# Adapted linear layers, then grouped-query attention over a paged key-value cache

A Trainium2 kernel in raw Bass, and a series of changes to it. Each change is traced through the code, then its result is given.

The kernel first runs three linear layers, two of them with low-rank parts, over 8 batches, keeps each sum in `y` and stores the transposed result, split into high and low float32r parts, in `xt_dram`. It then walks 64 units, one per key head and batch: the PE projects queries, keys and values, scores the queries against the gathered and the new keys and multiplies the turned probabilities by the values. GpSimd gathers cache rows and computes the low parts of the weights, ScalarE makes copies and exponentials, the Vector engine rotates, masks, reduces and transposes, and SP loads inputs and the later weight chunks and stores the output. Weight chunks arrive in `w_raw` and are split into `w_hi` and `w_lo`: nine by GpSimd ahead of its unit steps, then one in each of units 0 to 54. Every order between engines comes from counting semaphores with explicit waits.

## The inputs

The reference program's inputs, by name, type and shape:

~~~text
x: float32 [8, 128, 512]
itok_B_0_23: int32 [8]
itok_B_0_15: int32 [8]
itok_B_3_7: int32 [8]
itok_Bx16_0_63: int32 [8, 16]
itok_B_207_1644: int32 [8]
L0_cond_W: float32 [512, 512]
L0_cond_b: float32 [512]
L0_cond_lora_As: float32 [32, 512, 16]
L0_cond_lora_Bs: float32 [32, 16, 512]
L1_cond_weight: float32 [16, 512, 512]
L2_cond_A: float32 [8, 512, 16]
L2_cond_B: float32 [8, 16, 512]
L3_cond_Wq: float32 [4096, 512]
L3_cond_Wk: float32 [1024, 512]
L3_cond_Wv: float32 [1024, 512]
L3_cond_Wo: float32 [512, 4096]
L3_cond_q_norm_w: float32 [128]
L3_cond_k_norm_w: float32 [128]
L3_cond_k_cache: float32 [64, 32, 8, 128]
L3_cond_v_cache: float32 [64, 32, 8, 128]
~~~

## The kernel

This version passes the check below. Parts that the changes do not touch are left out, as marked.

~~~python
from contextlib import ExitStack
import numpy as np
import concourse.bass as bass
from concourse import mybir
ALU = mybir.AluOpType
ACT = mybir.ActivationFunctionType
F32 = mybir.dt.float32
F32R = mybir.dt.float32r
I32 = mybir.dt.int32
P = 128
B = 8
HID = 512
KT = HID // P
RANK = 16
SLOTS0, SLOTS1, SLOTS2 = 32, 16, 8
HQ, HK, D = 32, 8, 128
GROUP = HQ // HK
PAGES, PSIZE, NPP = 64, 32, 16
CACHE = NPP * PSIZE
CCH = CACHE // P
CH = CCH + 1
KEYS = CACHE + P
ROWS_PER_PAGE = PSIZE // CCH
UNITS = HK * B
WQKV = GROUP * D + 2 * D
WCOLS = KT * WQKV + GROUP * HID
WCH = WCOLS // B
AHEAD = B + 1
BLOCK = 32
NB = P // BLOCK
THETA = 10000.0
EPS = 1e-06
SCALE = 1.0 / float(np.sqrt(D))
LORA_SCALE = 2.0
NEG = -1e30
TWO_PI = 2.0 * np.pi
TURN_A = 6.28125
TURN_B = float(np.float32(np.round((TWO_PI - TURN_A) * 2.0**21) / 2.0**21))
TURN_C = float(TWO_PI - TURN_A - TURN_B)
ROUND_MAGIC = 1.5 * 2.0**23
PI_BELOW = float(np.nextafter(np.float32(np.pi), np.float32(0.0)))
def build(nc, x, x_t, ids0, ids1, ids2, table, lens, w0_t, bias0, lora_a, lora_b, w1_t, w2_b, w2_a,
          w_qkvo, q_norm, k_norm, k_rows, v_rows, inv_freq, row_in_table, ident_in, out):
    ctx = ExitStack()
    with ctx:
        def sem(name):
            return ctx.enter_context(nc.semaphore(name))
        def sb(name, shape, dt=F32, scope=ctx):
            return scope.enter_context(nc.sbuf_tensor(name, shape, dt))
        def pb(name, shape, scope=ctx):
            return scope.enter_context(nc.psum_tensor(name, shape, F32))
        w_hi = sb("w_hi", [P, 2, WCOLS], F32R)
        w_lo = sb("w_lo", [P, 2, WCOLS], F32R)
        w_raw = sb("w_raw", [P, 2, WCH])
        y = sb("y", [P, B, HID])
        cos_q = sb("cos_q", [P, B, D])
# ... lines 57 to 59 left out
        ident = sb("ident", [P, P])
        pos = sb("pos", [P, CACHE])
        len_f = sb("len_f", [P, B])
        row_id = sb("row_id", [P, UNITS], I32)
        neg_half = sb("neg_half", [P, GROUP + 1])
        x_s = sb("x_s", [P, 2, HID], F32R)
        k_raw = sb("k_raw", [P, CCH * D])
        v_raw = sb("v_raw", [P, CCH * D])
        k_row = sb("k_row", [P, 1], I32)
        v_row = sb("v_row", [P, 1], I32)
        xt_dram = nc.dram_tensor("xt_split", [B, P, 2, HID], F32).ap()
        w_raw_in = sem("w_raw_in")
        w_split = sem("w_split")
        w_rounded = sem("w_rounded")
        x_s_in, k_in, v_in = sem("x_s_in"), sem("k_in"), sem("v_in")
        k_row_set, v_row_set, row_id_set = sem("k_row_set"), sem("v_row_set"), sem("row_id_set")
        tables_in = sem("tables_in")
        def w_home(chunk):
            return ((chunk >> 3) & 1) * WCOLS + (chunk & 7) * WCH
        w_hi_flat = w_hi[:, :, :].rearrange("p s c -> p (s c)")
        w_lo_flat = w_lo[:, :, :].rearrange("p s c -> p (s c)")
        def weight_high(copy, chunk, raw):
            return copy(w_hi_flat[:, bass.ds(w_home(chunk), WCH)], raw)
        def weight_low(chunk, raw):
            hi = w_hi_flat[:, bass.ds(w_home(chunk), WCH)]
            lo = w_lo_flat[:, bass.ds(w_home(chunk), WCH)]
            return nc.gpsimd.tensor_tensor(lo, raw, hi.bitcast(F32), ALU.subtract)
        with ExitStack() as p1:
            def slot(s):
                return s % 2
            def turns_of_slot(i, s):
                return i + s // 2 + 1
            w0_hi = sb("w0_hi", [P, KT, HID], F32R, scope=p1)
            w0_lo = sb("w0_lo", [P, KT, HID], F32R, scope=p1)
            w0_raw = y[:, B - KT:, :]
            w1 = sb("w1", [P, 2, KT, HID], scope=p1)
            xb = sb("xb", [P, 2, HID], scope=p1)
# ... lines 97 to 136 left out
            def psem(name):
                return ctx.enter_context(nc.semaphore(name))
# ... lines 139 to 153 left out
            def one(t, at):
                return t[bass.ds(at, 1)].rearrange("a p k r -> p (a k) r") if len(t.shape) == 4 else t[bass.ds(at, 1)].rearrange("a p c -> (a p) c")
        with ExitStack() as p2:
# ... lines 157 to 187 left out
            def psem(name):
                return ctx.enter_context(nc.semaphore(name))
# ... lines 190 to 203 left out
            MIDDLE = KEYS - (512 - P)
            CUTS = ((KEYS - MIDDLE, KEYS), (0, KEYS - MIDDLE)), ((0, MIDDLE), (MIDDLE, KEYS))
            def keys_of(kt, u, lo, hi):
                return kt[:, bass.ds((u & 1) * KEYS + lo, hi - lo)]
            PAIR = 2 * P
            RUN = CH * GROUP * BLOCK
            def place_block(issuer, n, a, j):
                issuer.dma_start(prob_t[j * BLOCK:(j + 1) * BLOCK, bass.ds((n & 1) * NB * RUN + a * RUN, RUN)],
                                 blocks[a * BLOCK:(a + 1) * BLOCK, j, :, :, :].rearrange("p c h q -> p (c h q)")).then_inc(pt_in[j], 16)
            def turned_probs(u, c, pair):
                half = prob_t[:, bass.ds((u & 1) * NB * RUN, NB * RUN)]
                return half.rearrange("p (a c h q) -> p h a c q", a=NB, c=CH, h=GROUP)[:, 2 * pair:2 * pair + 2, :, c, :]
            def next_value(u):
                return v_next[:, bass.ds((u & 1) * D, D)]
            def score_slot(h):
                return P + (h % 2) * KEYS
            with nc.Block() as block:
                @block.sync
                def _(sp):
# ... lines 223 to 265 left out
                    def layers(i, s, input_next=True, weights_next=True, first=False, start=False):
                        if input_next:
                            first_input(i, s + 2)
                        if weights_next:
                            second_weights(i, s + 1, first=start)
                        third_adapter(i, s, first=first)
                    layers(0, 0, first=True, start=True)
                    layers(0, 1, first=True)
                    with sp.Fori(1, B // 2 - 1) as i:
                        layers(i, 0)
                        layers(i, 1)
                    layers(B // 2 - 1, 0, input_next=False)
                    layers(B // 2 - 1, 1, input_next=False, weights_next=False)
                    sp.wait_ge(xt_stored, 16)
                    sp.dma_start(x_s[:, :, :].bitcast(F32), xt_dram[0:1, :, :, :].rearrange("a p s c -> p (a s) c")).then_inc(x_s_in, 16)
                    def next_input(u):
                        sp.wait_ge(kv_proj, u)
                        sp.nop(nofuse=True)
                        sp.dma_start(x_s[:, :, :].bitcast(F32), xt_dram[bass.ds(u & 7, 1), :, :, :].rearrange("a p s c -> p (a s) c")).then_inc(x_s_in, 16)
                    def next_weights(n):
                        sp.wait_ge(w_split, n + AHEAD)
                        sp.nop(nofuse=True)
                        sp.dma_start(w_raw[:, 0, :], w_qkvo[bass.ds(n + AHEAD, 1), :, :].rearrange("a p c -> p (a c)")).then_inc(w_raw_in, 16)
                    def place_blocks(n, first=False):
                        sp.wait_ge(blocks_turned, GROUP * (n + 1))
                        sp.nop(nofuse=True)
                        if not first:
                            sp.wait_ge(pv_done, 2 * (n - 1))
                            sp.nop(nofuse=True)
                        for a in range(NB - 1):
                            for j in range(NB):
                                place_block(sp, n, a, j)
                    def store_out(u):
                        sp.wait_ge(y_added, u + 1)
                        sp.nop(nofuse=True)
                        sp.dma_start(out[bass.ds(u & 7, 1), :, :].rearrange("a p c -> p (a c)"),
                                     y[:, bass.ds(u & 7, 1), :].rearrange("p a c -> p (a c)")).then_inc(out_in, 16)
                    def step(n, inputs, weights, finished, first=False):
                        if inputs:
                            next_input(n + 2)
                        if weights:
                            next_weights(n + 1)
                        place_blocks(n, first)
                        if finished:
                            store_out(n - 2)
# ... lines 311 to 315 left out
                    step(1, True, True, False, first=True)
                    with sp.Fori(2, UNITS - AHEAD - 1) as n:
                        step(n, True, True, False)
                    with sp.Fori(UNITS - AHEAD - 1, UNITS - B + 2) as n:
# ... lines 320 to 328 left out
                def _(pool):
                    steps = [0]
                    def step(ins):
                        steps[0] += 1
                        ins.then_inc(pool_step, 1)
                        pool.wait_ge(pool_step, steps[0])
# ... lines 335 to 363 left out
                    nc.gpsimd.tensor_copy(wk_signed[:, 0:D // 2], wk_row[:, 0:D // 2])
                    nc.gpsimd.tensor_scalar(wk_signed[:, D // 2:], wk_row[:, D // 2:], -1.0, None, ALU.mult).then_inc(arg_set, 1)
                    pool.wait_ge(row_id_set, 1)
                    for row, row_set, raw, rows, arrived in ((k_row, k_row_set, k_raw, k_rows, k_in), (v_row, v_row_set, v_raw, v_rows, v_in)):
                        nc.gpsimd.tensor_copy(row[:, :], row_id[:, 0:1]).then_inc(row_set, 1)
                        pool.wait_ge(row_set, 1)
                        nc.gpsimd.indirect_dma_start(
                            raw[:, :], None, rows, bass.IndirectOffsetOnAxis(row[:, 0:1], axis=0)).then_inc(arrived, 16)
                    def load_chunk(j, at):
                        pool.dma_start(w_raw[:, at, :], one(w_qkvo, 2 * j + at)).then_inc(w_first_in[at], 16)
                    def split_chunk(j, at):
                        c = 2 * j + at
                        pool.wait_ge(w_first_in[at], 16 * (j + 1))
                        pool.nop(nofuse=True)
                        weight_high(nc.gpsimd.tensor_copy, c, w_raw[:, at, :]).then_inc(w_rounded, 1)
                        pool.wait_ge(w_rounded, c + 1)
                        weight_low(c, w_raw[:, at, :]).then_inc(w_split, 1)
                    load_chunk(0, 0)
                    load_chunk(0, 1)
                    with pool.Fori(0, (AHEAD - 1) // 2 - 1) as j:
                        for at in (0, 1):
                            split_chunk(j, at)
                            pool.wait_ge(w_split, 2 * j + at + 1)
                            pool.nop(nofuse=True)
                            load_chunk(j + 1, at)
                    split_chunk(AHEAD // 2 - 1, 0)
                    pool.wait_ge(w_split, AHEAD - 2)
                    load_chunk(AHEAD // 2, 0)
                    split_chunk(AHEAD // 2 - 1, 1)
                    split_chunk(AHEAD // 2, 0)
                    def gather(u, row, row_set, raw, rows, arrived):
                        pool.wait_ge(arrived, 16 * u)
                        pool.nop(nofuse=True)
                        nc.gpsimd.tensor_copy(row[:, :], row_id[:, bass.ds(u, 1)]).then_inc(row_set, 1)
                        pool.wait_ge(row_set, u + 1)
                        pool.nop(nofuse=True)
                        nc.gpsimd.indirect_dma_start(
                            raw[:, :], None, rows, bass.IndirectOffsetOnAxis(row[:, 0:1], axis=0)).then_inc(arrived, 16)
                    def next_keys(u):
                        pool.wait_ge(kc_turned, u)
                        gather(u, k_row, k_row_set, k_raw, k_rows, k_in)
                    def next_values(u):
                        pool.wait_ge(pv_done, 2 * u)
                        gather(u, v_row, v_row_set, v_raw, v_rows, v_in)
                    def sum_queries(u, first=False):
                        pool.wait_ge(q_rotated, u + 1)
                        if not first:
                            pool.wait_ge(rot_turned, u)
                        nc.gpsimd.tensor_tensor(rot[:, 0:GROUP, :], rot_a[:, 0:GROUP, :], rot_b[:, 0:GROUP, :], ALU.add).then_inc(q_summed, 1)
                    def norm_factors(u):
                        pool.wait_ge(var_done, u + 1)
                        nc.gpsimd.tensor_tensor(rstd[:, :], var[:, :], neg_half[:, :], ALU.pow).then_inc(rstd_done, 1)
                    def move_new_value(u, values):
                        pool.wait_ge(vn_out, u + 1)
                        if values:
                            pool.wait_ge(pv_done, 2 * u)
                        pool.nop(nofuse=True)
                        nc.gpsimd.tensor_copy(v_new[:, :], next_value(u)).then_inc(vn_moved, 1)
                    def step(n, weights, keys, last, first=False, second=False):
                        if not first:
                            move_new_value(n - 1, not second)
                            if not second:
                                next_values(n - 1)
                        if weights:
                            pool.wait_ge(w_rounded, n + AHEAD + 1)
                            weight_low(n + AHEAD, w_raw[:, 0, :]).then_inc(w_split, 1)
                        if not last:
                            sum_queries(n + 1)
                            norm_factors(n + 1)
                        if keys:
                            next_keys(n + 2)
                    sum_queries(0, first=True)
                    norm_factors(0)
                    next_keys(1)
                    step(0, True, True, False, first=True)
                    step(1, True, True, False, second=True)
                    with pool.Fori(2, UNITS - AHEAD) as n:
                        step(n, True, True, False)
                    with pool.Fori(UNITS - AHEAD, UNITS - 2) as n:
                        step(n, False, True, False)
                    step(UNITS - 2, False, False, False)
                    step(UNITS - 1, False, False, True)
                    move_new_value(UNITS - 1, True)
                    next_values(UNITS - 1)
                @block.scalar
                def _(act):
                    def copy(dst, src):
                        return nc.scalar.activation(dst, src, ACT.Copy)
                    act.dma_start(ids[:, 0, :], ids0).then_inc(ids_in, 16)
                    def input_high(i, s, first=False):
                        act.wait_ge(xt_in[slot(s)], 16 * turns_of_slot(i, s))
                        if not first:
                            act.wait_ge(base_done, 2 * i + s)
                        copy(xbt_hi[:, :], xbt[:, slot(s), :]).then_inc(xt_hi_out, 1)
                    def lora_high(e, first=False):
                        act.wait_ge(h0_done, e + 1)
                        if not first:
                            act.wait_ge(l0_done, e)
                        nc.scalar.activation(h0[0:RANK, :], ps_h0[0:RANK, 0:P], ACT.Copy, scale=LORA_SCALE).then_inc(h0_out, 1)
# ... lines 463 to 477 left out
                    def third_turned(e, first=False):
                        act.wait_ge(t3_done, e + 1)
                        if not first:
                            act.wait_ge(xt_stored, 16 * e)
                        copy(x3t[:, 0, :], ps_t3[:, :]).then_inc(t3_hi, 1)
                    def store(e):
                        act.wait_ge(t3_lo, e + 1)
                        act.dma_start(one(xt_dram, e), x3t[:, :, :].bitcast(F32)).then_inc(xt_stored, 16)
                    def layers(i, s, t2=True, t1=True, stored=True, h0_next=True, input_next=True, first=False, second=False):
                        t = 2 * i + s
                        if t2:
                            second_turned(t - 1, first=second)
                        if t1:
                            first_turned(t, first=first)
                        if stored:
                            store(t - 2)
                        if t2:
                            second_low_rank(t - 1, first=second)
                        if h0_next:
                            lora_high(t + 1)
                        if input_next:
                            input_high(i, s + 2)
                        if t2:
                            third_turned(t - 1, first=second)
# ... lines 502 to 518 left out
                    def copy(dst, src):
                        return nc.scalar.activation(dst, src, ACT.Copy)
                    def square(src, h):
                        nc.scalar.activation(junk[:, h, :], src, ACT.Square, accum_out=sq[:, h:h + 1]).then_inc(sq_done, 1)
# ... lines 523 to 528 left out
                    def key_squares(u):
                        act.wait_ge(kv_proj, u + 1)
                        square(ps_kv[:, 0:D], GROUP)
                    def scale_key(u):
                        act.wait_ge(key_summed, u + 1)
                        act.wait_ge(rstd_done, u + 1)
                        nc.scalar.activation(rot[:, GROUP, :], key_sum[:, :], ACT.Copy, scale=rstd[:, GROUP:GROUP + 1]).then_inc(key_scaled, 1)
                    def cached_high(u, bank, first=False):
                        act.wait_ge(kc_turned, u + 1)
                        if not first:
                            act.wait_ge(scores, GROUP * (u - 1))
                        copy(keys_of(kt_hi, u, 0, CACHE), bank[:, :]).then_inc(kc_hi_out, 1)
                    def rotated_high(u):
                        act.wait_ge(rot_turned, u + 1)
                        copy(qt_hi[:, :], ps_q[:, :])
                        copy(keys_of(kt_hi, u, CACHE, KEYS), ps_kv[:, 2 * D:3 * D]).then_inc(qt_hi_out, 1)
                    def out_high(u, pair, first=False):
                        act.wait_ge(pv_done, 2 * u + pair + 1)
# ... lines 547 to 549 left out
                    def new_value(u, first=False):
                        if not first:
                            act.wait_ge(vn_moved, u - 1)
                        copy(next_value(u), ps_kv[:, D:2 * D]).then_inc(vn_out, 1)
                    def exps(n, h):
                        act.wait_ge(low_done, GROUP * n + h + 1)
                        nc.scalar.activation(prob[:, h, :], prob[:, h, :], ACT.Exp, bias=low[:, h:h + 1], scale=-1.0,
                                             accum_out=total[:, h:h + 1]).then_inc(exp_done, 1)
                    def normalize(n, h):
                        act.wait_ge(inv_done, GROUP * n + h + 1)
                        nc.scalar.activation(prob[:, h, :], prob[:, h, :], ACT.Copy, scale=inv[:, h:h + 1]).then_inc(prob_done, 1)
                    def place_blocks(n, first=False):
                        act.wait_ge(blocks_turned, GROUP * (n + 1))
                        if not first:
                            act.wait_ge(pv_done, 2 * (n - 1))
                        for j in range(NB):
                            place_block(act, n, NB - 1, j)
                    def step(n, last, head=True, out=True, first=False):
                        if head:
                            out_high(n - 2, 1, first=first)
                        exps(n, 0)
                        exps(n, 1)
                        normalize(n, 0)
                        normalize(n, 1)
                        if not last:
                            query_squares(n + 1, range(GROUP))
                            key_squares(n + 1)
                            new_value(n + 1, first=not out)
                        exps(n, 2)
                        exps(n, 3)
                        normalize(n, 2)
                        if not last:
                            scale_key(n + 1)
                            cached_high(n + 1, ps_o1, first=not out)
                        normalize(n, 3)
                        if not last:
                            rotated_high(n + 1)
                        if out:
                            out_high(n - 1, 0, first=not head)
                        place_blocks(n, first=not head)
# ... lines 590 to 610 left out
                def _(pe):
                    def turn(dst, src, done):
                        for k in range(KT):
                            mm = nc.tensor.transpose(dst[:, k * P:(k + 1) * P], src[:, k * P:(k + 1) * P], ident[:, :])
                        mm.then_inc(done, 1)
# ... lines 616 to 635 left out
                    def lora_out(e, at):
                        pe.wait_ge(h0_out, e + 1)
                        nc.tensor.matmul(ps_l0[:, :], h0[:, :], b0[:, at, :], start=False, stop=True).then_inc(l0_done, 1)
# ... lines 639 to 654 left out
                    def layer_2_out(e, at):
                        pe.wait_ge(h2_out, e + 1)
                        nc.tensor.matmul(ps_l2[:, :], h2[:, :], a2[:, at, :], start=True, stop=True).then_inc(l2_done, 1)
                    def layers(i, s, l0=True, l1=True, l2=True, second=False):
                        t = 2 * i + s
                        if l2:
                            pe.wait_ge(x2_out, t)
                            turn(ps_t2, x2[:, slot(s - 1), :], t2_done)
                        if l1:
                            pe.wait_ge(x1_out, t + 1)
                            turn(ps_t1, x1[:, slot(s), :], t1_done)
                        if l0:
                            base(t + 1)
                        if l2:
                            layer_2_in(i, s - 1)
                        if l0:
                            lora_in(i, s + 1)
                        if l1:
                            layer_1(i, s)
                        if l2:
                            layer_2_out(t - 1, slot(s - 1))
                        if l0:
                            lora_out(t + 1, slot(s + 1))
                        if l2:
                            pe.wait_ge(x3_out, t)
                            if not second:
                                pe.wait_ge(t3_lo, t - 1)
                            turn(ps_t3, x3, t3_done)
# ... lines 683 to 695 left out
                    def weight_rows(unit, at, size):
                        home = ((unit >> 3) & 1) * WCOLS + at
                        return w_hi_flat[:, bass.ds(home, size)], w_lo_flat[:, bass.ds(home, size)]
# ... lines 699 to 705 left out
                    def project_queries(u, first=False):
                        pe.wait_ge(x_s_in, 16 * (u + 1))
                        if not first:
                            pe.wait_ge(w_split, ((u >> 3) << 3) + B)
                            pe.wait_ge(qt_lo_out, u)
                        project(ps_q[:, :], u, 0, GROUP * D).then_inc(q_proj, 1)
                    def project_new_key(u, first=False):
                        if not first:
                            pe.wait_ge(vn_out, u)
                        project(ps_kv[:, 0:2 * D], u, GROUP * D, 2 * D).then_inc(kv_proj, 1)
# ... lines 716 to 728 left out
                    def score_pair(n, pair):
                        pe.wait_ge(low_done, GROUP * n + 2 * pair)
                        heads = 2 * pair, 2 * pair + 1
                        def part(h, piece):
# ... lines 733 to 738 left out
                        for h in heads:
                            part(h, 1).then_inc(scores, 1)
                    def values(u, cached, first=False):
                        pe.wait_ge(v_in, 16 * (u + 1))
                        pe.wait_ge(vn_moved, u + 1)
# ... lines 744 to 755 left out
                    def put_out(u, first=False):
# ... lines 757 to 762 left out
                        mm.then_inc(out_proj, 1)
                    def step(n, last, out=True, pv=True, first=False):
                        pe.wait_ge(qt_lo_out, n + 1)
                        pe.wait_ge(kc_lo_out, n + 1)
                        score_pair(n, 0)
                        if not last:
                            project_queries(n + 1)
                        score_pair(n, 1)
                        if not last:
                            project_new_key(n + 1)
                            turn_cached(n + 1, ps_o1, 2 * (n - 1) if out else None)
                        if out:
                            put_out(n - 2, first=first)
                        if not last:
                            turn_rotated(n + 1)
                        if pv:
                            values(n - 1, n + 1 if last else n + 2, first=not out)
                    pe.wait_ge(w_split, B)
                    project_queries(0, first=True)
                    project_new_key(0, first=True)
# ... lines 783 to 801 left out
                def _(dve):
                    def rest(dst, src, high):
                        return nc.vector.tensor_tensor(dst, src, high.bitcast(F32), ALU.subtract)
                    def input_low(i, s):
                        dve.wait_ge(xt_hi_out, 2 * i + s + 1)
                        rest(xbt_lo[:, :], xbt[:, slot(s), :], xbt_hi[:, :]).then_inc(xt_lo_out, 1)
                    def third_turned(e):
                        dve.wait_ge(t3_hi, e + 1)
                        rest(x3t[:, 1, :], ps_t3[:, :], x3t[:, 0, :]).then_inc(t3_lo, 1)
                    def first_sum(i, s):
                        dve.wait_ge(l0_done, 2 * i + s + 1)
                        dve.wait_ge(x_in[slot(s)], 16 * turns_of_slot(i, s))
                        nc.vector.tensor_tensor(x1[:, slot(s), :], ps_l0[:, :], xb[:, slot(s), :], ALU.add).then_inc(x1_out, 1)
                    def second_sum(e, at):
                        dve.wait_ge(l1_done, e + 1)
                        nc.vector.tensor_tensor(x2[:, at, :], ps_l1[:, :], x1[:, at, :], ALU.add).then_inc(x2_out, 1)
                    def third_sum(e, at, first=False):
                        dve.wait_ge(l2_done, e + 1)
                        if not first:
                            dve.wait_ge(y_out, e)
                        nc.vector.tensor_tensor(x3[:, :], ps_l2[:, :], x2[:, at, :], ALU.add).then_inc(x3_out, 1)
                    def keep_sum(e):
                        dve.wait_ge(x3_out, e + 1)
                        nc.vector.tensor_copy(y[:, bass.ds(e, 1), :].rearrange("p a c -> p (a c)"), x3[:, :]).then_inc(y_out, 1)
                    def rotary_tables(w, signed, cs, sn):
                        half = D // 2
                        def wide(w, cut):
                            return w[:, cut].rearrange("p (b d) -> p b d", b=1).broadcast_to([P, B, half])
# ... lines 830 to 832 left out
                        ins.then_inc(tables_set, 1)
                    def layers(i, s, l0=True, l1=True, l2=True, input_next=True, second=False):
                        t = 2 * i + s
                        if input_next:
                            input_low(i, s + 2)
                        if l1:
                            second_sum(t, slot(s))
                        if l2:
                            dve.wait_ge(x2_out, t)
                            third_sum(t - 1, slot(s - 1), first=second)
                        if l0:
                            dve.wait_ge(x2_out, t)
                            first_sum(i, s + 1)
                        if l2:
                            keep_sum(t - 1)
                        if l2:
                            third_turned(t - 1)
                    nc.vector.memset(h0[:, :], 1.0).then_inc(ones_set, 1)
                    input_low(0, 0)
                    for k in range(KT):
# ... lines 853 to 856 left out
                    dve.wait_ge(tables_in, 16 * 6)
                    nc.vector.tensor_scalar(tab8[:, :], tab_i[:, :], float(ROWS_PER_PAGE), None, ALU.mult).then_inc(tab8_set, 1)
                    dve.wait_ge(tab8_set, 1)
                    nc.vector.tensor_tensor(
                        row_id[:, :].rearrange("p (g b) -> p g b", g=HK), part_row[:, :].rearrange("p (g b) -> p g b", g=HK),
                        tab8[:, :].rearrange("p (g b) -> p g b", g=1).broadcast_to([P, HK, B]), ALU.add).then_inc(row_id_set, 1)
                    layers(0, 0, l2=False)
                    layers(0, 1, second=True)
                    with dve.Fori(1, B // 2 - 1) as i:
                        layers(i, 0)
                        layers(i, 1)
                    layers(B // 2 - 1, 0, input_next=False)
                    dve.wait_ge(trig_done, 1)
                    rotary_tables(wq_row, wq_signed, cos_q, sin_q)
                    layers(B // 2 - 1, 1, l0=False, input_next=False)
                    def rest(dst, src, high):
                        return nc.vector.tensor_tensor(dst, src, high.bitcast(F32), ALU.subtract)
                    def set_mask(u):
                        nc.vector.tensor_scalar(mask[:, 0:CACHE], pos[:, :], len_f[:, bass.ds(u & 7, 1)], NEG,
                                                ALU.is_ge, ALU.mult).then_inc(mask_set, 1)
                    def swap(src, heads):
                        return src.rearrange("p (h s d) -> p h s d", h=heads, s=2)
                    def halves(u, table, heads):
                        for o in (0, D // 2):
                            yield slice(o, o + D // 2), slice(D // 2 - o, D - o), table[:, bass.ds(u & 7, 1), o:o + D // 2].broadcast_to([P, heads, D // 2])
                    def rotate_queries(u, first=False):
                        dve.wait_ge(q_proj, u + 1)
                        if not first:
                            dve.wait_ge(q_summed, u)
                        q = ps_q[:, :].rearrange("p (h d) -> p h d", h=GROUP)
                        nc.vector.tensor_tensor(rot_a[:, 0:GROUP, :], q, cos_q[:, bass.ds(u & 7, 1), :].broadcast_to([P, GROUP, D]), ALU.mult)
                    def rotate_queries_rest(u):
                        q = ps_q[:, :].rearrange("p (h d) -> p h d", h=GROUP)
                        for here, there, sines in halves(u, sin_q, GROUP):
                            ins = nc.vector.tensor_tensor(rot_b[:, 0:GROUP, here], q[:, :, there], sines, ALU.mult)
                        ins.then_inc(q_rotated, 1)
                    def variances(u, first=False):
                        dve.wait_ge(sq_done, (GROUP + 1) * (u + 1))
                        dve.wait_ge(vn_out, u + 1)
                        if not first:
                            dve.wait_ge(rstd_done, u)
                        nc.vector.tensor_scalar(var[:, :], sq[:, :], 1.0 / D, EPS, ALU.mult, ALU.add).then_inc(var_done, 1)
                    def rotate_key(u, first=False):
                        if not first:
                            dve.wait_ge(key_scaled, u)
                        key = ps_kv[:, 0:D].rearrange("p (h d) -> p h d", h=1)
                        nc.vector.tensor_tensor(rot_a[:, GROUP:, :], key, cos_k[:, bass.ds(u & 7, 1), :], ALU.mult)
                        for here, there, sines in halves(u, sin_k, 1):
                            ins = nc.vector.tensor_tensor(rot_b[:, GROUP:, here], key[:, :, there], sines, ALU.mult)
                        ins.then_inc(key_rotated, 1)
                        dve.wait_ge(key_rotated, u + 1)
                        nc.vector.tensor_tensor(key_sum[:, :], rot_a[:, GROUP, :], rot_b[:, GROUP, :], ALU.add).then_inc(key_summed, 1)
                    def gains(u, first=False):
                        dve.wait_ge(rstd_done, u + 1)
                        nc.vector.tensor_scalar(q_gain[:, :], rstd[:, 0:GROUP], -SCALE, None, ALU.mult).then_inc(gain_done, 1)
                    def weights_high(n):
                        dve.wait_ge(w_raw_in, 16 * (n + 1))
                        weight_high(nc.vector.tensor_copy, n + AHEAD, w_raw[:, 0, :]).then_inc(w_rounded, 1)
                    def cached_low(u, bank):
                        dve.wait_ge(kc_hi_out, u + 1)
                        rest(keys_of(kt_lo, u, 0, CACHE), bank[:, :], keys_of(kt_hi, u, 0, CACHE)).then_inc(kc_lo_out, 1)
                    def rotated_low(u):
                        dve.wait_ge(qt_hi_out, u + 1)
                        rest(qt_lo[:, :], ps_q[:, :], qt_hi[:, :])
                        rest(keys_of(kt_lo, u, CACHE, KEYS), ps_kv[:, 2 * D:3 * D], keys_of(kt_hi, u, CACHE, KEYS)).then_inc(qt_lo_out, 1)
                    def out_low(u, pair):
                        dve.wait_ge(ot_hi_out, 2 * u + pair + 1)
                        half = slice(pair * PAIR, (pair + 1) * PAIR)
                        rest(ot_lo[:, half], ps_o[pair][:, 0:PAIR], ot_hi[:, half]).then_inc(ot_lo_out, 1)
                    def lowest(n, h):
                        dve.wait_ge(scores, GROUP * n + h + 1)
                        dve.nop(nofuse=True)
                        nc.vector.tensor_tensor_reduce(
                            out=prob[:, h, :], in0=ps_s[:, score_slot(h):score_slot(h) + KEYS], in1=mask[:, :], scale=q_gain[:, h:h + 1], scalar=3.0e38,
                            op0=ALU.add, op1=ALU.min, accum_out=low[:, h:h + 1]).then_inc(low_done, 1)
                    def inverse(n, h):
                        dve.wait_ge(exp_done, GROUP * n + h + 1)
                        nc.vector.reciprocal(inv[:, h:h + 1], total[:, h:h + 1]).then_inc(inv_done, 1)
                    def add_out(u):
                        dve.wait_ge(out_proj, u + 1)
                        yb = y[:, bass.ds(u & 7, 1), :].rearrange("p a c -> p (a c)")
                        nc.vector.tensor_tensor(yb, ps_x[:, :], yb, ALU.add).then_inc(y_added, 1)
                    def turn_blocks(n, h, first=False):
                        dve.wait_ge(prob_done, GROUP * n + h + 1)
# ... lines 941 to 945 left out
                    def step(n, weights, last, head=True, out=True, first=False):
                        if head:
                            out_low(n - 2, 1)
                        dve.wait_ge(mask_set, n + 1)
                        dve.wait_ge(gain_done, n + 1)
                        if not first:
                            dve.wait_ge(blocks_turned, GROUP * n)
                        lowest(n, 0)
                        lowest(n, 1)
                        if weights:
                            weights_high(n)
                        inverse(n, 0)
                        inverse(n, 1)
                        if not last:
                            rotate_queries(n + 1)
                            rotate_queries_rest(n + 1)
                        lowest(n, 2)
                        lowest(n, 3)
                        turn_blocks(n, 0, first)
                        if not last:
                            variances(n + 1)
                            rotate_key(n + 1)
                        turn_blocks(n, 1)
                        inverse(n, 2)
                        inverse(n, 3)
                        if head:
                            add_out(n - 2)
                        turn_blocks(n, 2)
                        if not last:
                            rotated_low(n + 1)
                            gains(n + 1)
                        turn_blocks(n, 3)
                        if not last:
                            cached_low(n + 1, ps_o1)
                        if out:
                            out_low(n - 1, 0)
                        if not last:
                            dve.wait_ge(low_done, GROUP * (n + 1))
                            set_mask(n + 1)
                    dve.wait_ge(tables_set, 1)
                    rotate_queries(0, first=True)
                    rotate_queries_rest(0)
                    rotary_tables(wk_row, wk_signed, cos_k, sin_k)
                    variances(0, first=True)
                    dve.wait_ge(tables_set, 2)
                    rotate_key(0, first=True)
                    dve.wait_ge(x2_out, B)
                    third_sum(B - 1, slot(B - 1))
                    gains(0)
                    cached_low(0, ps_x)
                    rotated_low(0)
                    keep_sum(B - 1)
                    third_turned(B - 1)
                    dve.wait_ge(y_out, B)
                    nc.vector.memset(mask[:, CACHE:], 0.0)
                    set_mask(0)
                    step(0, True, False, head=False, out=False, first=True)
                    step(1, True, False, head=False)
                    with dve.Fori(2, UNITS - AHEAD) as n:
                        step(n, True, False)
                    with dve.Fori(UNITS - AHEAD, UNITS - 1) as n:
                        step(n, False, False)
                    step(UNITS - 1, False, True)
                    out_low(UNITS - 2, 1)
                    add_out(UNITS - 2)
                    out_low(UNITS - 1, 0)
                    out_low(UNITS - 1, 1)
                    add_out(UNITS - 1)
def kernel(x, itok_B_0_23, itok_B_0_15, itok_B_3_7, itok_Bx16_0_63, itok_B_207_1644, L0_cond_W, L0_cond_b,
           L0_cond_lora_As, L0_cond_lora_Bs, L1_cond_weight, L2_cond_A, L2_cond_B, L3_cond_Wq, L3_cond_Wk,
           L3_cond_Wv, L3_cond_Wo, L3_cond_q_norm_w, L3_cond_k_norm_w, L3_cond_k_cache, L3_cond_v_cache):
    import concourse.bacc as bacc
    from concourse.bass_utils import run_bass_kernel_spmd
    def tiles(a):
        a = np.asarray(a)
        a = a.reshape(*a.shape[:-2], KT, P, a.shape[-1])
        return np.moveaxis(a, -3, -2)
    def swap(a):
        return np.swapaxes(np.asarray(a), -1, -2)
    wq = tiles(swap(L3_cond_Wq)).reshape(P, KT, HK, GROUP * D)
    wk = tiles(swap(L3_cond_Wk)).reshape(P, KT, HK, D)
# ... lines 1027 to 1030 left out
    def cache_rows(a):
        a = np.asarray(a).reshape(PAGES, ROWS_PER_PAGE, CCH, HK, D)
        return a.transpose(3, 0, 1, 2, 4).reshape(HK * PAGES * ROWS_PER_PAGE, CCH * D)
# ... lines 1034 to 1063 left out
    for name, a in arrays.items():
        a = np.ascontiguousarray(a)
        sent[f"{name}_dram"] = a
        args.append(nc.dram_tensor(f"{name}_dram", a.shape, mybir.dt.from_np(a.dtype), kind="ExternalInput").ap())
    args.append(nc.dram_tensor("out_dram", (B, P, HID), F32, kind="ExternalOutput").ap())
# ... lines 1069 to 1072 left out
~~~

## The check

Each version is built for the chip and then run in the instruction-level simulator with its race detector on. The run must end, and the outputs must be finite and agree with the reference within bounds. A version can fail by a data race (a PSUM bank conflict among them), a semaphore race, a deadlock, NaN or inf, wrong values, a read of memory that it has not written, or a refusal by the build. The simulator fills memory that was never written with NaN and refuses most reads of bytes that still belong to an earlier tile.

## Change 1, to the kernel above

~~~diff
--- before.py
+++ after.py
@@ -78,6 +78,8 @@
             return ((chunk >> 3) & 1) * WCOLS + (chunk & 7) * WCH
         w_hi_flat = w_hi[:, :, :].rearrange("p s c -> p (s c)")
         w_lo_flat = w_lo[:, :, :].rearrange("p s c -> p (s c)")
+        def raw_weights(chunk):
+            return w_raw[:, bass.ds(chunk & 1, 1), :].rearrange("p a c -> p (a c)")
         def weight_high(copy, chunk, raw):
             return copy(w_hi_flat[:, bass.ds(w_home(chunk), WCH)], raw)
         def weight_low(chunk, raw):
@@ -283,9 +285,10 @@
                         sp.nop(nofuse=True)
                         sp.dma_start(x_s[:, :, :].bitcast(F32), xt_dram[bass.ds(u & 7, 1), :, :, :].rearrange("a p s c -> p (a s) c")).then_inc(x_s_in, 16)
                     def next_weights(n):
-                        sp.wait_ge(w_split, n + AHEAD)
+                        sp.wait_ge(w_split, n + AHEAD - 1)
                         sp.nop(nofuse=True)
-                        sp.dma_start(w_raw[:, 0, :], w_qkvo[bass.ds(n + AHEAD, 1), :, :].rearrange("a p c -> p (a c)")).then_inc(w_raw_in, 16)
+                        sp.dma_start(w_raw[:, bass.ds((n + AHEAD) & 1, 1), :].rearrange("p a c -> p (a c)"),
+                                     w_qkvo[bass.ds(n + AHEAD, 1), :, :].rearrange("a p c -> p (a c)")).then_inc(w_raw_in, 16)
                     def place_blocks(n, first=False):
                         sp.wait_ge(blocks_turned, GROUP * (n + 1))
                         sp.nop(nofuse=True)
@@ -419,6 +422,12 @@
                             pool.wait_ge(pv_done, 2 * u)
                         pool.nop(nofuse=True)
                         nc.gpsimd.tensor_copy(v_new[:, :], next_value(u)).then_inc(vn_moved, 1)
+                    def set_mask(u, first=False):
+                        if not first:
+                            pool.wait_ge(low_done, GROUP * u)
+                            pool.nop(nofuse=True)
+                        nc.gpsimd.tensor_scalar(mask[:, 0:CACHE], pos[:, :], len_f[:, bass.ds(u & 7, 1)], NEG,
+                                                ALU.is_ge, ALU.mult).then_inc(mask_set, 1)
                     def step(n, weights, keys, last, first=False, second=False):
                         if not first:
                             move_new_value(n - 1, not second)
@@ -426,15 +435,19 @@
                                 next_values(n - 1)
                         if weights:
                             pool.wait_ge(w_rounded, n + AHEAD + 1)
-                            weight_low(n + AHEAD, w_raw[:, 0, :]).then_inc(w_split, 1)
+                            weight_low(n + AHEAD, raw_weights(n + AHEAD)).then_inc(w_split, 1)
                         if not last:
                             sum_queries(n + 1)
                             norm_factors(n + 1)
                         if keys:
                             next_keys(n + 2)
+                        if not last:
+                            set_mask(n + 1)
                     sum_queries(0, first=True)
                     norm_factors(0)
                     next_keys(1)
+                    nc.gpsimd.memset(mask[:, CACHE:], 0.0)
+                    set_mask(0, first=True)
                     step(0, True, True, False, first=True)
                     step(1, True, True, False, second=True)
                     with pool.Fori(2, UNITS - AHEAD) as n:
@@ -871,9 +884,6 @@
                     layers(B // 2 - 1, 1, l0=False, input_next=False)
                     def rest(dst, src, high):
                         return nc.vector.tensor_tensor(dst, src, high.bitcast(F32), ALU.subtract)
-                    def set_mask(u):
-                        nc.vector.tensor_scalar(mask[:, 0:CACHE], pos[:, :], len_f[:, bass.ds(u & 7, 1)], NEG,
-                                                ALU.is_ge, ALU.mult).then_inc(mask_set, 1)
                     def swap(src, heads):
                         return src.rearrange("p (h s d) -> p h s d", h=heads, s=2)
                     def halves(u, table, heads):
@@ -911,7 +921,7 @@
                         nc.vector.tensor_scalar(q_gain[:, :], rstd[:, 0:GROUP], -SCALE, None, ALU.mult).then_inc(gain_done, 1)
                     def weights_high(n):
                         dve.wait_ge(w_raw_in, 16 * (n + 1))
-                        weight_high(nc.vector.tensor_copy, n + AHEAD, w_raw[:, 0, :]).then_inc(w_rounded, 1)
+                        weight_high(nc.vector.tensor_copy, n + AHEAD, raw_weights(n + AHEAD)).then_inc(w_rounded, 1)
                     def cached_low(u, bank):
                         dve.wait_ge(kc_hi_out, u + 1)
                         rest(keys_of(kt_lo, u, 0, CACHE), bank[:, :], keys_of(kt_hi, u, 0, CACHE)).then_inc(kc_lo_out, 1)
@@ -979,9 +989,6 @@
                             cached_low(n + 1, ps_o1)
                         if out:
                             out_low(n - 1, 0)
-                        if not last:
-                            dve.wait_ge(low_done, GROUP * (n + 1))
-                            set_mask(n + 1)
                     dve.wait_ge(tables_set, 1)
                     rotate_queries(0, first=True)
                     rotate_queries_rest(0)
@@ -997,8 +1004,6 @@
                     keep_sum(B - 1)
                     third_turned(B - 1)
                     dve.wait_ge(y_out, B)
-                    nc.vector.memset(mask[:, CACHE:], 0.0)
-                    set_mask(0)
                     step(0, True, False, head=False, out=False, first=True)
                     step(1, True, False, head=False)
                     with dve.Fori(2, UNITS - AHEAD) as n:
~~~

The change alternates the steady-state weight chunks between both slots of `w_raw`, issuing each load one split earlier, and moves the writes of `mask` from the Vector engine to GpSimd. Two things are to be checked: whether `w_raw_in` at `16 * (n + 1)` proves chunk `n + AHEAD` landed, and whether every `mask` write on GpSimd follows the last earlier use of those bytes.

`next_weights(n)` loads chunk `n + 9` and adds 16 to `w_raw_in` once `w_split` reaches `n + 8`. The preload splits chunks 0 to 8, so `w_split` is 9 with no steady-state split done. Load 1 (chunk 10) needs 9, and nothing of chunk 9. SP's `step` puts `next_input` ahead of it; `kv_proj` 2 follows `score_pair(0, 1)`, which waits for `low_done` 2. That is `lowest(0, 1)`, which the Vector engine issues before `weights_high(0)`.

So the increment of `w_raw_in` from 16 to 32 is not ordered after `weights_high(0)`'s wait for 16. The Trainium skill's page "DMA: Bandwidth & Descriptors" states that up to 16 DMA engines finish independently, and that a second DMA in flight can fill the first one's count. The wait can pass with chunk 9 incomplete: a semaphore race.

The GpSimd `memset` and `set_mask(0, first=True)` follow no earlier use of `mask` by name; the lines that place it in memory are left out. `set_mask(n + 1)` waits for `low_done` at `4 * (n + 1)`, which counts all four `lowest` reads of unit `n`. Between units that half holds.

Verdict: it fails with a semaphore race.

Result: the version failed with a semaphore race.

~~~text
SemaphoreRace: SP (I-443) increments semaphore 100:w_raw_in from 16 to 32 and is not ordered after DVE (I-3101)'s wait for it >= 16, which can be met by SP (I-436) (incremented it to 16) and also by this update: on hardware the wait may pass after either.
~~~

## Change 2, to the kernel above

~~~diff
--- before.py
+++ after.py
@@ -283,9 +283,10 @@
                         sp.nop(nofuse=True)
                         sp.dma_start(x_s[:, :, :].bitcast(F32), xt_dram[bass.ds(u & 7, 1), :, :, :].rearrange("a p s c -> p (a s) c")).then_inc(x_s_in, 16)
                     def next_weights(n):
-                        sp.wait_ge(w_split, n + AHEAD)
+                        sp.wait_ge(w_split, n + AHEAD - 1)
                         sp.nop(nofuse=True)
-                        sp.dma_start(w_raw[:, 0, :], w_qkvo[bass.ds(n + AHEAD, 1), :, :].rearrange("a p c -> p (a c)")).then_inc(w_raw_in, 16)
+                        sp.dma_start(w_raw[:, bass.ds((n + AHEAD) & 1, 1), :].rearrange("p a c -> p (a c)"),
+                                     w_qkvo[bass.ds(n + AHEAD, 1), :, :].rearrange("a p c -> p (a c)")).then_inc(w_raw_in, 16)
                     def place_blocks(n, first=False):
                         sp.wait_ge(blocks_turned, GROUP * (n + 1))
                         sp.nop(nofuse=True)
~~~

The change makes `next_weights` load chunk `n + AHEAD` into slot `(n + AHEAD) & 1` of `w_raw` and wait for one fewer count of `w_split`. Two things are to be checked: whether `w_split` at `n + AHEAD - 1` means that the destination slot is no longer being read, and whether `weight_high` and `weight_low` read the slot holding chunk `n + AHEAD`.

The loads now alternate: load 0 puts chunk 9 in slot 1, load 1 puts chunk 10 in slot 0. Load 1 waits for `w_split` 9, which the preload reaches by splitting chunk 8. `weights_high(0)` still reads `w_raw[:, 0, :]`, and that copy is counted only by `w_rounded` 10; the subtraction behind it brings `w_split` to 10. A wait for 9 covers neither. `next_input`, ahead of the load in SP's `step`, adds `kv_proj` 2, which stands behind `score_pair(0, 1)` and its wait for `low_done` 2. That count is `lowest(0, 1)`, issued before `weights_high(0)`. Load 1 can therefore overwrite slot 0 under the Vector engine's copy: a data race on `w_raw`.

Both readers take slot 0 for every steady-state chunk, while odd chunks lie in slot 1, so the weights would also be wrong; that shows only in a comparison of outputs. Loads 0 and 1 can also be in flight together on `w_raw_in`. Load 1's increment follows its write, so the write is met first.

Verdict: it fails with a data race.

Result: the version failed with a data race.

~~~text
RaceCondition: Single-core race (core 0)
WRITE(w_raw) without proper synchronization with prior op READ(w_raw) which is DVE instruction #82, but this WRITE is only synchronized with DVE instructions through #81. The current op is SDMA packets on HWDGE queue of SP (qSPDynamicHW) engines 0,1,2,3,4,5,6,7,8,9,10,11,12,13,14,15 (#69 on engine 0).
Prior Instruction I-3062 : DVE TensorCopy wait:S[w_raw_in]>=16 out=[dt.float32r@w_hi_set+5760:[[10240, 128], [1, 640]]] in=[dt.float32@w_raw_set:[[1280, 128], [1, 640]]]  update:S[w_rounded]++1
Current Instruction I-443 :  SP DMACopy out=[dt.float32@w_raw_set:[[1280, 128], [1, 640]]] in=[dt.float32@w_qkvo_dram_set+819200:[[640, 128], [1, 640]]] queue=qSPDynamicHW mode=Copy oob_is_err=True cce_op=AluOpType.bypass single_packet=False ant_dge_precooked=True  update:S[w_raw_in]+=16
~~~

## Change 3, to the kernel above

~~~diff
--- before.py
+++ after.py
@@ -78,6 +78,8 @@
             return ((chunk >> 3) & 1) * WCOLS + (chunk & 7) * WCH
         w_hi_flat = w_hi[:, :, :].rearrange("p s c -> p (s c)")
         w_lo_flat = w_lo[:, :, :].rearrange("p s c -> p (s c)")
+        def raw_weights(chunk):
+            return w_raw[:, bass.ds(chunk & 1, 1), :].rearrange("p a c -> p (a c)")
         def weight_high(copy, chunk, raw):
             return copy(w_hi_flat[:, bass.ds(w_home(chunk), WCH)], raw)
         def weight_low(chunk, raw):
@@ -426,7 +428,7 @@
                                 next_values(n - 1)
                         if weights:
                             pool.wait_ge(w_rounded, n + AHEAD + 1)
-                            weight_low(n + AHEAD, w_raw[:, 0, :]).then_inc(w_split, 1)
+                            weight_low(n + AHEAD, raw_weights(n + AHEAD)).then_inc(w_split, 1)
                         if not last:
                             sum_queries(n + 1)
                             norm_factors(n + 1)
@@ -911,7 +913,7 @@
                         nc.vector.tensor_scalar(q_gain[:, :], rstd[:, 0:GROUP], -SCALE, None, ALU.mult).then_inc(gain_done, 1)
                     def weights_high(n):
                         dve.wait_ge(w_raw_in, 16 * (n + 1))
-                        weight_high(nc.vector.tensor_copy, n + AHEAD, w_raw[:, 0, :]).then_inc(w_rounded, 1)
+                        weight_high(nc.vector.tensor_copy, n + AHEAD, raw_weights(n + AHEAD)).then_inc(w_rounded, 1)
                     def cached_low(u, bank):
                         dve.wait_ge(kc_hi_out, u + 1)
                         rest(keys_of(kt_lo, u, 0, CACHE), bank[:, :], keys_of(kt_hi, u, 0, CACHE)).then_inc(kc_lo_out, 1)
~~~

The change adds `raw_weights`, which picks a slot of `w_raw` by chunk parity, and uses it in the steady-state calls of `weight_high` and `weight_low`. Two things are to be checked: whether the slot read for chunk `n + AHEAD` is the one `next_weights` filled with it, and whether the `w_split` wait in `next_weights` keeps a load off bytes still being read.

Every steady-state load still writes `w_raw[:, 0, :]`, whatever the parity of chunk `n + 9`. Slot 1 was last filled in the preload: `pool.Fori(0, (AHEAD - 1) // 2 - 1)` runs j = 0, 1, 2, and its last `load_chunk(j + 1, at)` puts chunk 7 there. `raw_weights` picks slot 1 for odd chunks. At n = 0 both `weight_high` and `weight_low` of chunk 9 thus read chunk 7. The 28 odd chunks from 9 to 63 are all split from it. Their high and low parts agree with each other, yet they are the wrong weights, and chunk 9's lie at column 5760, in the half that `weight_rows` selects for units 8 to 15.

Load n waits for `w_split` at `n + 9`, so `weight_low` of chunk `n + 8` is complete, and it had waited for `w_rounded` at `n + 9`. Both readers are finished before slot 0 is overwritten, and slot 1 is no longer written. Nothing races and the bytes are initialised; the output carries wrong projections.

Verdict: it gives wrong values.

Result: the version gave wrong values.

~~~text
output 0 (8, 128, 512): relative error 1.127e+00 (under 2e-2 is asked for); farthest at (4, 114, 143): 56.41907501220703 for -65.54196166992188
~~~

## Change 4, to the kernel above

~~~diff
--- before.py
+++ after.py
@@ -78,6 +78,8 @@
             return ((chunk >> 3) & 1) * WCOLS + (chunk & 7) * WCH
         w_hi_flat = w_hi[:, :, :].rearrange("p s c -> p (s c)")
         w_lo_flat = w_lo[:, :, :].rearrange("p s c -> p (s c)")
+        def raw_weights(chunk):
+            return w_raw[:, bass.ds(chunk & 1, 1), :].rearrange("p a c -> p (a c)")
         def weight_high(copy, chunk, raw):
             return copy(w_hi_flat[:, bass.ds(w_home(chunk), WCH)], raw)
         def weight_low(chunk, raw):
@@ -283,9 +285,10 @@
                         sp.nop(nofuse=True)
                         sp.dma_start(x_s[:, :, :].bitcast(F32), xt_dram[bass.ds(u & 7, 1), :, :, :].rearrange("a p s c -> p (a s) c")).then_inc(x_s_in, 16)
                     def next_weights(n):
-                        sp.wait_ge(w_split, n + AHEAD)
+                        sp.wait_ge(w_split, n + AHEAD - 1)
                         sp.nop(nofuse=True)
-                        sp.dma_start(w_raw[:, 0, :], w_qkvo[bass.ds(n + AHEAD, 1), :, :].rearrange("a p c -> p (a c)")).then_inc(w_raw_in, 16)
+                        sp.dma_start(w_raw[:, bass.ds((n + AHEAD) & 1, 1), :].rearrange("p a c -> p (a c)"),
+                                     w_qkvo[bass.ds(n + AHEAD, 1), :, :].rearrange("a p c -> p (a c)")).then_inc(w_raw_in, 16)
                     def place_blocks(n, first=False):
                         sp.wait_ge(blocks_turned, GROUP * (n + 1))
                         sp.nop(nofuse=True)
@@ -419,6 +422,12 @@
                             pool.wait_ge(pv_done, 2 * u)
                         pool.nop(nofuse=True)
                         nc.gpsimd.tensor_copy(v_new[:, :], next_value(u)).then_inc(vn_moved, 1)
+                    def set_mask(u, first=False):
+                        if not first:
+                            pool.wait_ge(low_done, GROUP * u)
+                            pool.nop(nofuse=True)
+                        nc.gpsimd.tensor_scalar(mask[:, 0:CACHE], pos[:, :], len_f[:, bass.ds(u & 7, 1)], NEG,
+                                                ALU.is_ge, ALU.mult).then_inc(mask_set, 1)
                     def step(n, weights, keys, last, first=False, second=False):
                         if not first:
                             move_new_value(n - 1, not second)
@@ -435,6 +444,8 @@
                     sum_queries(0, first=True)
                     norm_factors(0)
                     next_keys(1)
+                    nc.gpsimd.memset(mask[:, CACHE:], 0.0)
+                    set_mask(0, first=True)
                     step(0, True, True, False, first=True)
                     step(1, True, True, False, second=True)
                     with pool.Fori(2, UNITS - AHEAD) as n:
@@ -871,9 +882,6 @@
                     layers(B // 2 - 1, 1, l0=False, input_next=False)
                     def rest(dst, src, high):
                         return nc.vector.tensor_tensor(dst, src, high.bitcast(F32), ALU.subtract)
-                    def set_mask(u):
-                        nc.vector.tensor_scalar(mask[:, 0:CACHE], pos[:, :], len_f[:, bass.ds(u & 7, 1)], NEG,
-                                                ALU.is_ge, ALU.mult).then_inc(mask_set, 1)
                     def swap(src, heads):
                         return src.rearrange("p (h s d) -> p h s d", h=heads, s=2)
                     def halves(u, table, heads):
@@ -911,7 +919,7 @@
                         nc.vector.tensor_scalar(q_gain[:, :], rstd[:, 0:GROUP], -SCALE, None, ALU.mult).then_inc(gain_done, 1)
                     def weights_high(n):
                         dve.wait_ge(w_raw_in, 16 * (n + 1))
-                        weight_high(nc.vector.tensor_copy, n + AHEAD, w_raw[:, 0, :]).then_inc(w_rounded, 1)
+                        weight_high(nc.vector.tensor_copy, n + AHEAD, raw_weights(n + AHEAD)).then_inc(w_rounded, 1)
                     def cached_low(u, bank):
                         dve.wait_ge(kc_hi_out, u + 1)
                         rest(keys_of(kt_lo, u, 0, CACHE), bank[:, :], keys_of(kt_hi, u, 0, CACHE)).then_inc(kc_lo_out, 1)
@@ -979,9 +987,6 @@
                             cached_low(n + 1, ps_o1)
                         if out:
                             out_low(n - 1, 0)
-                        if not last:
-                            dve.wait_ge(low_done, GROUP * (n + 1))
-                            set_mask(n + 1)
                     dve.wait_ge(tables_set, 1)
                     rotate_queries(0, first=True)
                     rotate_queries_rest(0)
@@ -997,8 +1002,6 @@
                     keep_sum(B - 1)
                     third_turned(B - 1)
                     dve.wait_ge(y_out, B)
-                    nc.vector.memset(mask[:, CACHE:], 0.0)
-                    set_mask(0)
                     step(0, True, False, head=False, out=False, first=True)
                     step(1, True, False, head=False)
                     with dve.Fori(2, UNITS - AHEAD) as n:
~~~

The change alternates `next_weights` and the Vector engine's `weights_high` between the slots of `w_raw`, and replaces the Vector engine's `mask` writes with a `set_mask` on GpSimd, called before its steps. Two things are to be checked: whether `weight_low` subtracts from the same raw chunk that `weight_high` rounded, and whether `mask_set` reaches `n + 1` for every unit the Vector engine's `step` waits on.

Load 0 puts chunk 9 in slot 1, and `weights_high(0)` rounds it from there through `raw_weights`. GpSimd still calls `weight_low(n + AHEAD, w_raw[:, 0, :])`, so for chunk 9 it reads slot 0, filled by `load_chunk(AHEAD // 2, 0)` with chunk 8. The subtraction mixes two chunks. It is also unprotected: load 1 writes chunk 10 to slot 0 after `w_split` 9, which the preload already gives, while this subtraction is what brings the count to 10. The `kv_proj` 2 wait in `next_input` reaches back, on the Vector engine, only to `lowest(0, 1)`, issued before `weights_high(0)`. The load's write to slot 0 is thus unordered with GpSimd's read: a data race on `w_raw`.

`mask_set` has a fault too. GpSimd calls `set_mask` once, giving 1, while the Vector engine's `step(1, ...)` waits for 2. That wait lies behind all of its `step(0, ...)`, whereas the load and the subtraction need only counts raised in the engines' `step(0, ...)` or earlier, so the race comes first. The overlapping counts on `w_raw_in` follow load 1's write.

Verdict: it fails with a data race.

Result: the version failed with a data race.

~~~text
RaceCondition: Single-core race (core 0)
WRITE(w_raw) without proper synchronization with prior op READ(w_raw) which is Pool instruction #79, but this WRITE is only synchronized with Pool instructions through #78. The current op is SDMA packets on HWDGE queue of SP (qSPDynamicHW) engines 0,1,2,3,4,5,6,7,8,9,10,11,12,13,14,15 (#69 on engine 0).
Prior Instruction I-1103 :  PL TensorTensor wait:S[w_rounded]>=10 out=[dt.float32r@w_lo_set+5760:[[10240, 128], [1, 640]]] in=[dt.float32@w_raw_set:[[1280, 128], [1, 640]], dt.float32@w_hi_set+5760:[[10240, 128], [1, 640]]] op=AluOpType.subtract  update:S[w_split]++1
[cut]
~~~

## Change 5, to the kernel above

~~~diff
--- before.py
+++ after.py
@@ -419,11 +419,7 @@
                             pool.wait_ge(pv_done, 2 * u)
                         pool.nop(nofuse=True)
                         nc.gpsimd.tensor_copy(v_new[:, :], next_value(u)).then_inc(vn_moved, 1)
-                    def step(n, weights, keys, last, first=False, second=False):
-                        if not first:
-                            move_new_value(n - 1, not second)
-                            if not second:
-                                next_values(n - 1)
+                    def step(n, weights, keys, values, last):
                         if weights:
                             pool.wait_ge(w_rounded, n + AHEAD + 1)
                             weight_low(n + AHEAD, w_raw[:, 0, :]).then_inc(w_split, 1)
@@ -432,19 +428,19 @@
                             norm_factors(n + 1)
                         if keys:
                             next_keys(n + 2)
+                        move_new_value(n, values)
+                        if values:
+                            next_values(n)
                     sum_queries(0, first=True)
                     norm_factors(0)
                     next_keys(1)
-                    step(0, True, True, False, first=True)
-                    step(1, True, True, False, second=True)
-                    with pool.Fori(2, UNITS - AHEAD) as n:
-                        step(n, True, True, False)
+                    step(0, True, True, False, False)
+                    with pool.Fori(1, UNITS - AHEAD) as n:
+                        step(n, True, True, True, False)
                     with pool.Fori(UNITS - AHEAD, UNITS - 2) as n:
-                        step(n, False, True, False)
-                    step(UNITS - 2, False, False, False)
-                    step(UNITS - 1, False, False, True)
-                    move_new_value(UNITS - 1, True)
-                    next_values(UNITS - 1)
+                        step(n, False, True, True, False)
+                    step(UNITS - 2, False, False, True, False)
+                    step(UNITS - 1, False, False, True, True)
                 @block.scalar
                 def _(act):
                     def copy(dst, src):
~~~

The change moves `move_new_value` and `next_values` on GpSimd from the start of the following step to the end of unit `n`'s own step, and rewrites the step calls and loop bounds. Two things are to be checked: whether each unit's move and gather is still issued once with the right `pv_done` wait, and whether no GpSimd wait there depends on work that GpSimd issues later.

`step(0, True, True, False, False)` calls `move_new_value(0, False)`; no earlier unit uses `v_new`. The loops over 1 to 54 and 55 to 61, then steps 62 and 63, call `move_new_value(n, True)` and `next_values(n)` once each. That is 64 moves, and 63 gathers after the initial one. Each but the move of unit 0 waits for `pv_done` at `2 * n`, two counts for every unit up to `n - 1`, so `values(n - 1)` has finished with `v_new` and `v_raw`. The weights flag holds for 0 to 54, chunks 9 to 63, and keys for 0 to 61, units 2 to 63.

`pv_done` at `2 * n` needs `values(n - 1)` in the PE's `step(n)`, which waits for `v_in` 16n and `vn_moved` n. GpSimd's step n - 1 supplies both; for n = 1 the initial gather supplies `v_in`. `vn_out` at `n + 1` needs `new_value(n)`, which waits for `vn_moved` n - 1, from step n - 2. The move still falls between `next_keys(n + 2)` and step n + 1's `weight_low`, so GpSimd's issue order is unchanged and no wait depends on its later work.

Verdict: it passes the check.

Result: the version passed the check.

## Change 6, to the kernel above

~~~diff
--- before.py
+++ after.py
@@ -78,6 +78,8 @@
             return ((chunk >> 3) & 1) * WCOLS + (chunk & 7) * WCH
         w_hi_flat = w_hi[:, :, :].rearrange("p s c -> p (s c)")
         w_lo_flat = w_lo[:, :, :].rearrange("p s c -> p (s c)")
+        def raw_weights(chunk):
+            return w_raw[:, bass.ds(chunk & 1, 1), :].rearrange("p a c -> p (a c)")
         def weight_high(copy, chunk, raw):
             return copy(w_hi_flat[:, bass.ds(w_home(chunk), WCH)], raw)
         def weight_low(chunk, raw):
@@ -283,9 +285,10 @@
                         sp.nop(nofuse=True)
                         sp.dma_start(x_s[:, :, :].bitcast(F32), xt_dram[bass.ds(u & 7, 1), :, :, :].rearrange("a p s c -> p (a s) c")).then_inc(x_s_in, 16)
                     def next_weights(n):
-                        sp.wait_ge(w_split, n + AHEAD)
+                        sp.wait_ge(w_split, n + AHEAD - 1)
                         sp.nop(nofuse=True)
-                        sp.dma_start(w_raw[:, 0, :], w_qkvo[bass.ds(n + AHEAD, 1), :, :].rearrange("a p c -> p (a c)")).then_inc(w_raw_in, 16)
+                        sp.dma_start(w_raw[:, bass.ds((n + AHEAD) & 1, 1), :].rearrange("p a c -> p (a c)"),
+                                     w_qkvo[bass.ds(n + AHEAD, 1), :, :].rearrange("a p c -> p (a c)")).then_inc(w_raw_in, 16)
                     def place_blocks(n, first=False):
                         sp.wait_ge(blocks_turned, GROUP * (n + 1))
                         sp.nop(nofuse=True)
@@ -426,7 +429,7 @@
                                 next_values(n - 1)
                         if weights:
                             pool.wait_ge(w_rounded, n + AHEAD + 1)
-                            weight_low(n + AHEAD, w_raw[:, 0, :]).then_inc(w_split, 1)
+                            weight_low(n + AHEAD, raw_weights(n + AHEAD)).then_inc(w_split, 1)
                         if not last:
                             sum_queries(n + 1)
                             norm_factors(n + 1)
@@ -911,7 +914,7 @@
                         nc.vector.tensor_scalar(q_gain[:, :], rstd[:, 0:GROUP], -SCALE, None, ALU.mult).then_inc(gain_done, 1)
                     def weights_high(n):
                         dve.wait_ge(w_raw_in, 16 * (n + 1))
-                        weight_high(nc.vector.tensor_copy, n + AHEAD, w_raw[:, 0, :]).then_inc(w_rounded, 1)
+                        weight_high(nc.vector.tensor_copy, n + AHEAD, raw_weights(n + AHEAD)).then_inc(w_rounded, 1)
                     def cached_low(u, bank):
                         dve.wait_ge(kc_hi_out, u + 1)
                         rest(keys_of(kt_lo, u, 0, CACHE), bank[:, :], keys_of(kt_hi, u, 0, CACHE)).then_inc(kc_lo_out, 1)
~~~

The change alternates the steady-state weight chunks between both slots of `w_raw`, in the load and in both readers, and lets `next_weights` start one split earlier. Two things are to be checked: whether `w_split` at `n + AHEAD - 1` means that the slot being loaded has been fully read, and whether `w_raw_in` at `16 * (n + 1)` proves that chunk `n + AHEAD` has landed.

Load n writes slot `(n + AHEAD) & 1`, which last held chunk `n + 7`. `weight_low` of that chunk raises `w_split` to `n + 8` and had waited for `w_rounded` at `n + 8`, so both readers are done. Load 0 puts chunk 9 over chunk 7 after 8 splits; load 1 puts chunk 10 over chunk 8 after 9. `raw_weights` gives both readers the same slot. The bytes are safe.

Both loads count on `w_raw_in`, from 0 to 16 and from 16 to 32. The preload alone brings `w_split` to 9, so load 1 does not wait for chunk 9 to be rounded. Ahead of it in SP's `step`, `next_input` waits for `kv_proj` 2, which follows `score_pair(0, 1)` and `low_done` 2, given by `lowest(0, 1)` before `weights_high(0)`. Load 1's increments can therefore meet the Vector engine's wait for 16. The Trainium skill's page "DMA: Bandwidth & Descriptors" says early completions of a second DMA can fill the count before the first has landed. Sixteen does not prove chunk 9: a semaphore race.

Verdict: it fails with a semaphore race.

Result: the version failed with a semaphore race.

~~~text
SemaphoreRace: SP (I-443) increments semaphore 100:w_raw_in from 16 to 32 and is not ordered after DVE (I-3070)'s wait for it >= 16, which can be met by SP (I-436) (incremented it to 16) and also by this update: on hardware the wait may pass after either.
~~~
